# A change to a kernel

A Trainium2 kernel in raw Bass. Each change is traced through the code before it is run; then its result is given, and at the end why.

## The inputs

From the reference program:

~~~python
kernel_name = 'mk_adaln_d1_jaxref_r8_2f5bc7'
~~~

The reference program's inputs, by name, type and shape:

~~~text
L0_attn_x: float32 [16, 256, 128]
L0_attn_W_DQ: float32 [128, 32]
L0_attn_W_UQ: float32 [32, 128]
L0_attn_W_QR: float32 [32, 64]
L0_attn_W_DKV: float32 [128, 32]
L0_attn_W_UK: float32 [32, 128]
L0_attn_W_UV: float32 [32, 128]
L0_attn_W_KR: float32 [128, 4]
L0_attn_W_O: float32 [128, 128]
L0_ffn_norm_weight: float32 [128]
L0_ffn_router_weight: float32 [8, 128]
L0_ffn_gate_up_weight: float32 [8, 704, 128]
L0_ffn_down_weight: float32 [8, 128, 352]
L0_ffn_residual_alpha: float32 []
L0_c: float32 [16, 128]
L0_wmod: float32 [128, 768]
~~~

## The kernel

This version passes the check below. Parts that the changes do not touch are left out, as marked.

~~~python
import math
import numpy as np
import concourse.bass as bass
from concourse import mybir
from contextlib import ExitStack
B, S, D = 16, 256, 128
P = 128
T = S // P
H, DH, DR, DL = 16, 8, 4, 32
DQK = DH + DR
E, HID = 8, 352
HW = 3 * P
NT = B * T
NTOK = B * S
LN_EPS, RMS_EPS = 1e-5, 1e-6
SC = 1.0 / math.sqrt(DQK)
E_HI = float(np.exp(np.float32(80.0) * np.float32(SC)))
E_LO = float(np.exp(np.float32(-80.0) * np.float32(SC)))
HG = 8
QR = HG * DQK
NG = H // HG
COMBOS = [(0, 0), (0, 1), (1, 0), (0, 2), (2, 0), (1, 1)]
NC = len(COMBOS)
STAGES = (-2, -1, 0, 1, 2, 3)
KST = 96
NPAIR = H // 2
VW = 32
QBLK = NTOK // P + 1
QROWS = QBLK * P
DUMMY = E * QBLK
NBLK = (2 * NTOK) // P + E - 1
PAYW = D + 2
PADID = 1 << 20
C_ID, C_UT, C_ONE, C_MASK, C_TRIG, C_SIGN = 0, 128, 256, 384, 512, 1024
C_IOTA = C_SIGN + NG * QR
C_BASE0 = C_IOTA + E
C_ID0 = C_BASE0 + E
C_BLK = C_ID0 + 4
C_PAD = C_BLK + NBLK
CW = C_PAD + PAYW
W_A, W_B, W_QA, W_QB, W_K, W_V, W_O, W_R = 0, 128, 256, 448, 640, 832, 960, 1088
W_NW, W_AL, W_CT, WW = 1096, 1097, 1098, 1114
def adaln_kernel(nc, x, consts, wsmall, wmod, gup, down, out):
    fp32, bf16 = mybir.dt.float32, mybir.dt.bfloat16
    i32, u32 = mybir.dt.int32, mybir.dt.uint32
    ALU, ACT, AX = mybir.AluOpType, mybir.ActivationFunctionType, mybir.AxisListType
    queue = nc.dram_tensor("queue", [(DUMMY + 1) * P, PAYW], fp32).ap()
    ydram = nc.dram_tensor("ydram", [2 * NTOK, D], fp32).ap()
    qdram = nc.dram_tensor("qdram", [2, 3, QR, NG * S], bf16).ap()
    kdram = nc.dram_tensor("kdram", [2, 3, QR, NG * S], bf16).ap()
    modrow = nc.dram_tensor("modrow", [B, 5 * D], fp32).ap()
    ctx = ExitStack()
    with ctx:
        def sb(name, shape, dt=fp32):
            return ctx.enter_context(nc.sbuf_tensor(name, shape, dt))
        def sem(name):
            return ctx.enter_context(nc.semaphore(name))
        cst = sb("cst", [P, CW])
        ws = sb("ws", [P, WW])
        wm = sb("wm", [P, 6 * D])
        xall = sb("xall", [P, NT * D])
        gu = sb("gu", [P, E * 2 * HID])
        dn = sb("dn", [P, E * 3 * D])
# ... lines 64 to 68 left out
        rstd1 = sb("rstd1", [P, NT])
        shift1 = sb("shift1", [P, NT])
        tmp1 = sb("tmp1", [P, 2, NT])
        mhalf = sb("mhalf", [P, NT])
        epst = sb("epst", [P, 2 * T])
# ... lines 74 to 80 left out
        bc = sb("bc", [P, 2, 4 * D])
# ... lines 82 to 84 left out
        qs = sb("qs", [QR, 3, NG * S], bf16)
        ks = sb("ks", [QR, 3, NG * S], bf16)
        rq = sb("rq", [QR, NG * S])
        rk = sb("rk", [QR, NG * S])
        stq = sb("stq", [P, 2, H, S], bf16)
        stk = sb("stk", [P, 2, H, S], bf16)
        va = sb("va", [P, 2, T, H * VW])
        pt = sb("pt", [P, NPAIR, 2, 2 * S])
        ot = sb("ot", [P, 4, S])
        rden = sb("rden", [P, T, H])
        at = sb("at", [P, T, H * DH])
        aTs = sb("aTs", [P, S])
        wog = sb("wog", [P, D])
        st2 = sb("st2", [P, T, 6])
        mv2 = sb("mv2", [P, T, 2])
        ve2 = sb("ve2", [P, T])
        rstd2 = sb("rstd2", [P, T])
        t1 = sb("t1", [P, T, D])
        h2 = sb("h2", [P, T, D])
        gbh = sb("gbh", [P, T, D])
        h2Ts = sb("h2Ts", [P, S])
        sqj = sb("sqj", [P, D])
        ss = sb("ss", [P, T])
        ve3 = sb("ve3", [P, T])
        rstd3 = sb("rstd3", [P, T])
        pl = sb("pl", [P, 2, T, 2, PAYW])
# ... lines 111 to 123 left out
        dest = sb("dest", [P, 2, T * 2], u32)
        idf = sb("idf", [P, T * 2])
        SCB = [ctx.enter_context(nc.psum_tensor(f"SC{n}", [P, 2, 512], fp32)) for n in range(2)]
        OB, FA, FB, BK = (ctx.enter_context(nc.psum_tensor(n, [P, 512], fp32)) for n in ("OB", "FA", "FB", "BK"))
        ident = cst[:, C_ID:C_ID + P]
# ... lines 129 to 140 left out
        bc_in, scat = [s["bc_in0"], s["bc_in1"]], [s["scat0"], s["scat1"]]
        DMA = 16
        def need(eng, sm, value):
            if isinstance(value, int) and value <= 0:
                return
            eng.wait_ge(sm, value)
        def apart(eng):
            eng.wait_ge(s["cst_in"], DMA)
        def schedule(eng, emit):
            def stages(i):
                return [0 <= i - behind < B for behind in STAGES]
            for i in range(-2, 4):
                emit((0, i), *stages(i))
            with eng.Fori(2, 7) as j:
                emit((j, 0), *stages(4))
                emit((j, 1), *stages(5))
            for i in range(14, B + 3):
                emit((0, i), *stages(i))
        def batches(i):
            return [(i[0], i[1] - behind) for behind in STAGES]
        def num(b):
            return 2 * b[0] + b[1]
        def par(b):
            return b[1] % 2
        def half(b):
            return b[0] + b[1] // 2
        def xtile(b, t=0, n=T):
            if isinstance(b[0], int):
                return slice((num(b) * T + t) * D, (num(b) * T + t + n) * D)
            return bass.ds(b[0] * (2 * T * D) + (b[1] * T + t) * D, n * D)
        def col(b, n=1):
            if isinstance(b[0], int):
                return slice(num(b) * n, num(b) * n + n)
            return bass.ds(b[0] * (2 * n) + b[1] * n, n)
        first = ExitStack()
        block = first.enter_context(nc.Block())
        @block.sync
        def _(sp):
            xv = x.rearrange("b (t p) d -> p (b t) d", p=P)
            xs = xall[:, :].rearrange("p (n d) -> p n d", d=D)
            sp.dma_start(ws[:, :], wsmall).then_inc(s["ws_in"], DMA)
            sp.dma_start(wm[:, :], wmod).then_inc(s["wm_in"], DMA)
            for n in range(4):
                sp.dma_start(xs[:, 8 * n:8 * n + 8, :], xv[:, 8 * n:8 * n + 8, :]).then_inc(s["x_in"], DMA)
            sp.dma_start(cst[:, :], consts).then_inc(s["cst_in"], DMA)
            sp.dma_start(gu[:, :], gup).then_inc(s["w_in"], DMA)
            sp.dma_start(dn[:, :], down).then_inc(s["w_in"], DMA)
            sp.wait_ge(s["mrow_ready"], 1)
            sp.dma_start(modrow, mrow[:, :]).then_inc(s["modrow_out"], DMA)
            sp.wait_ge(s["cst_in"], DMA)
            sp.dma_start(queue[DUMMY * P:(DUMMY + 1) * P, :], cst[:, C_PAD:C_PAD + PAYW]).then_inc(s["dummy_out"], DMA)
            sp.wait_ge(s["modrow_out"], DMA)
            sp.wait_ge(s["z_stack"], 4)
            def load_bc(a):
                need(sp, s["base_ready"], num(a) - 1)
                src = modrow[col(a), 0:4 * D].to_broadcast([P, 4 * D])
                sp.dma_start(bc[:, par(a), :], src).then_inc(bc_in[par(a)], DMA)
            def part_out(parts, dram, arrived, ready, written, f):
                apart(sp)
                for r in ready:
                    need(sp, s[r], num(f) + 1)
                need(sp, s["pv_done"], 4 * num(f) - 7)
                sp.dma_start(dram[par(f)].rearrange("s q n -> q s n"), parts[:, :, :]).then_inc(s[written], DMA)
            def stack(dram, dst, arrived, written, side, f):
                need(sp, s[written], DMA * num(f) + DMA)
                need(sp, s["sc_done"], NPAIR * num(f) - NPAIR)
                for n, combo in enumerate(COMBOS):
                    sp.dma_start(dst[n * DQK:(n + 1) * DQK, par(f), :, :],
                                 dram[par(f), combo[side]].rearrange("(r h) (g n) -> r (h g) n", h=HG, g=NG))\
                      .then_inc(arrived[par(f)], DMA)
            def emit(i, front, vproj, attn, back, norm, route):
                f, v, a, r, u, q = batches(i)
                if front:
                    part_out(qs, qdram, stq_in, ("q1_ready", "q2_ready", "q3_ready"), "q_out", f)
                    part_out(ks, kdram, stk_in, ("k1_ready", "k2_ready", "k3_ready"), "k_out", f)
                if attn:
                    load_bc(a)
                if front:
                    stack(qdram, stq, stq_in, "q_out", 0, f)
                    stack(kdram, stk, stk_in, "k_out", 1, f)
            schedule(sp, emit)
        @block.tensor
        def _(pe):
# ... lines 224 to 236 left out
            def scores(a, p):
                if p == 0:
                    need(pe, stq_in[par(a)], (half(a) + 1) * (DMA * NC))
                    need(pe, stk_in[par(a)], (half(a) + 1) * (DMA * NC))
                need(pe, s["exp_done"], NPAIR * num(a) + (p - 1))
                for hh in range(2):
                    h = 2 * p + hh
                    dst = SCB[p % 2][:, hh, :]
                    mm(dst[:, 0:S], stk[0:KST, par(a), h, 0:P], stq[0:KST, par(a), h, 0:S], start=True, stop=True)
                    last = mm(dst[:, S:S + P], stk[0:KST, par(a), h, P:S], stq[0:KST, par(a), h, P:S],
                              start=True, stop=True)
                last.then_inc(s["sc_done"], 1)
# ... lines 249 to 261 left out
            def emit(i, front, vproj, attn, back, norm, route):
# ... lines 263 to 267 left out
                if route:
# ... lines 269 to 273 left out
                    R = FB[:, 0:3 * E]
# ... lines 275 to 370 left out
        @block.scalar
# ... lines 372 to 377 left out
            def exps(a, p):
                need(act, s["sc_done"], NPAIR * num(a) + (p + 1))
                need(act, s["pv_done"], 4 * num(a) + (p // 2 - 3))
                af(pt[:, p, :, 0:S + P], SCB[p % 2][:, :, 0:S + P], ACT.Exp, scale=SC)\
                    .then_inc(s["exp_done"], 1)
            def copy_out(a, hf):
                need(act, s["pv_done"], 4 * num(a) + (2 * hf + 2))
                need(act, s["ot_done"], num(a))
                af(ot[:, 2 * hf:2 * hf + 2, :].rearrange("p g n -> p (g n)"), OB[:, :], ACT.Copy)\
                    .then_inc(s["o_ready"], 1)
# ... lines 388 to 467 left out
        @block.vector
        def _(dve):
            V = nc.vector
# ... lines 471 to 522 left out
            def clip(a, p):
                need(dve, s["exp_done"], NPAIR * num(a) + (p + 1))
                diag = pt[:, p, :, :].rearrange("p h (n c) -> p (h n) c", c=2 * P)[:, :, 0:P]
                stt(out=diag, in0=diag, scalar=E_LO, in1=mask4[:, :, :], op0=ALU.max, op1=ALU.min)
                off = pt[:, p, :, P:2 * P]
                ts(off, off, E_LO, E_HI, ALU.max, ALU.min).then_inc(s["clip_done"], 1)
# ... lines 529 to 674 left out
        @block.gpsimd
        def _(pool):
            G = nc.gpsimd
            for st in (stq, stk):
                for par_ in range(2):
                    G.memset(st[64:KST, par_, :, :], 0.0).then_inc(s["z_stack"], 1)
            pool.wait_ge(s["z_stack"], 4)
            G.memset(epst[:, 0:T], LN_EPS)
            G.memset(epst[:, T:2 * T], RMS_EPS)
            G.memset(mhalf[:, :], -0.5).then_inc(s["z_half"], 1)
            G.memset(va[:, :, :, :], 1.0).then_inc(s["z_va"], 1)
            pool.wait_ge(s["z_half"], 1)
            pool.wait_ge(s["mv1_ready"], 1)
            G.tensor_tensor(rstd1[:, :], tmp1[:, 1, :], mhalf[:, :], ALU.pow).then_inc(s["rstd1_ready"], 1)
            def emit(i, front, vproj, attn, back, norm, route):
                f, v, a, r, u, q = batches(i)
                if norm:
                    need(pool, s["ss_ready"], 2 * num(u) + 2)
                    G.tensor_tensor(ve3[:, :], ss[:, :], epst[:, T:2 * T], ALU.add)\
                        .then_inc(s["ve3_ready"], 1)
                    need(pool, s["ve3_ready"], num(u) + 1)
                    need(pool, s["lg_ready"], num(u))
                    need(pool, s["pl_ready"], num(u))
                    G.tensor_tensor(rstd3[:, :], ve3[:, :], mhalf[:, 0:T], ALU.pow).then_inc(s["rstd3_ready"], 1)
                    for t in range(T):
                        last = G.tensor_tensor(gbh[:, t, :], h2[:, t, :], bc[:, par(u), 3 * D:4 * D], ALU.mult)
                    last.then_inc(s["gbh_ready"], 1)
                    need(pool, s["gbh_ready"], num(u) + 1)
                    G.tensor_tensor(xall[:, xtile(u)], xall[:, xtile(u)], gbh[:, :, :].rearrange("p t d -> p (t d)"),
                                    ALU.add).then_inc(s["base_ready"], 1)
                if back:
                    need(pool, bc_in[par(r)], (half(r) + 1) * DMA)
                    need(pool, s["wo_done"], num(r))
                    G.tensor_tensor(wog[:, :], ws[:, W_O:W_O + D], bc[:, par(r), 0:D], ALU.mult)\
                        .then_inc(s["wog_ready"], 1)
                if route:
                    apart(pool)
                    need(pool, s["dest_ready"], num(q) + 1)
                    need(pool, s["pl_ready"], num(q) + 1)
                    for t in range(T):
                        for k in range(2):
                            G.indirect_dma_start(
                                queue, bass.IndirectOffsetOnAxis(dest[:, par(q), 2 * t + k:2 * t + k + 1], 0),
                                pl[:, par(q), t, k, :], None).then_inc(scat[par(q)], DMA)
                if front:
                    need(pool, s["k2_ready"], num(f) + 1)
                    G.tensor_tensor(ks[:, 2, :], rk[:, :], ks[:, 1, :], ALU.subtract).then_inc(s["k3_ready"], 1)
                    need(pool, s["q2_ready"], num(f) + 1)
                    G.tensor_tensor(qs[:, 2, :], rq[:, :], qs[:, 1, :], ALU.subtract).then_inc(s["q3_ready"], 1)
                if back:
                    need(pool, s["mv2_ready"], num(r) + 1)
                    G.tensor_tensor(ve2[:, :], mv2[:, :, 1], epst[:, 0:T], ALU.add).then_inc(s["ve2_ready"], 1)
                    need(pool, s["ve2_ready"], num(r) + 1)
                    need(pool, s["h2_ready"], num(r))
                    G.tensor_tensor(rstd2[:, :], ve2[:, :], mhalf[:, 0:T], ALU.pow).then_inc(s["rstd2_ready"], 1)
            schedule(pool, emit)
        first.close()
        block = ctx.enter_context(nc.Block())
        NE1 = E - 1
        XBUF = 8
        UNR2 = XBUF
        M0, M1 = 2, (NBLK - 2) // UNR2
        cnt = sb("cnt", [P, E])
        cnti = sb("cnti", [P, E], i32)
        nbf = sb("nbf", [P, E])
        bend = sb("bend", [P, E])
        padi = sb("padi", [1, E], i32)
        wrow = sb("wrow", [P, E])
        ge = sb("ge", [1, NBLK, E])
        gw = sb("gw", [1, NBLK, NE1])
        bf_ = sb("bf_", [1, 3, NBLK])
        bi = sb("bi", [1, 2, NBLK], i32)
        xb = sb("xb", [P, XBUF, PAYW])
        xTs = sb("xTs", [P, 2, P])
        sg = sb("sg", [P, 2, HID])
        hid = sb("hid", [P, 2, HW])
        hTs = sb("hTs", [P, 2, HW])
        ysb = sb("ysb", [P, XBUF, D])
        gba = pt[:, 0:2, :, :].rearrange("p s h c -> p (s h c)").rearrange("p (b d) -> p b d", d=D)
        NCH = 8
        TCH = NT // NCH
        ybuf = [st[:, :, :, :].rearrange("p a h n -> p (a h n)").bitcast(fp32) for st in (stq, stk)]
        GUB, HB, XP, YP = SCB, (OB, FA), FB, BK
        names2 = """table_step table_ready pad_ready padded gu_ready gba_in xt_done xts_ready gu_done
            sg_ready hid_ready z_hid ht_done hts_ready y_done y_ready yin0 yin1 yin2 yin3 yin4 yin5 yin6 yin7
            sum1 sum2 sum3 out_done""".split()
        s.update({n: sem(n) for n in names2})
        xb_in = [sem(f"xb_in{n}") for n in range(XBUF)]
        yscat = [sem(f"yscat{n}") for n in range(XBUF)]
        def nb_(k):
            return UNR2 * k[0] + k[1]
        def slot(k):
            return k[1] % XBUF
        def uses(k):
            return k[0] + k[1] // XBUF
        def at_block(k):
            return slice(nb_(k), nb_(k) + 1) if isinstance(k[0], int) else bass.ds(k[0] * UNR2 + k[1], 1)
        def block_steps(eng, step):
            step((0, -2), True, False, False, False)
            step((0, -1), True, True, False, False)
            step((0, 0), True, True, True, False)
            for n in range(1, M0 * UNR2):
                step((0, n), True, True, True, True)
            with eng.Fori(M0, M1) as m:
                for n in range(UNR2):
                    step((m, n), True, True, True, True)
            for n in range(M1 * UNR2, NBLK - 2):
                step((0, n), True, True, True, True)
            step((0, NBLK - 2), False, True, True, True)
            step((0, NBLK - 1), False, False, True, True)
            step((0, NBLK), False, False, False, True)
        def plus(k, n):
            return (k[0], k[1] + n)
        @block.sync
        def _(sp):
            sp.wait_ge(s["pad_ready"], 1)
            for e in range(E):
                row = sp.value_load(padi[0:1, e:e + 1], min_val=0, max_val=DUMMY * P - P)
                sp.dma_start(queue[bass.ds(row, P), :], cst[:, C_PAD:C_PAD + PAYW]).then_inc(s["padded"], DMA)
            sp.wait_ge(scat[0], B // 2 * 4 * DMA)
            sp.wait_ge(scat[1], B // 2 * 4 * DMA)
            sp.wait_ge(s["dummy_out"], DMA)
            sp.wait_ge(s["padded"], E * DMA)
            sp.wait_ge(s["table_ready"], 1)
            def load(b):
                apart(sp)
                need(sp, yscat[slot(b)], uses(b) * DMA)
                row = sp.value_load(bi[0:1, 1, at_block(b)], min_val=0, max_val=DUMMY * P)
                sp.dma_start(xb[:, slot(b), :], queue[bass.ds(row, P), :]).then_inc(xb_in[slot(b)], DMA)
            for n in range(UNR2):
                load((0, n))
            gb_rows = modrow[:, 4 * D:5 * D].rearrange("(o b) d -> o b d", o=1)
            sp.dma_start(gba[:, :, :], gb_rows.to_broadcast([P, B, D])).then_inc(s["gba_in"], DMA)
            with sp.Fori(1, M1) as m:
                for n in range(UNR2):
                    load((m, n))
            for n in range(M1 * UNR2, NBLK):
                load((0, n))
            for n in range(XBUF):
                sp.wait_ge(yscat[n], (NBLK - n + XBUF - 1) // XBUF * DMA)
            yv = ydram.rearrange("(k n p) d -> p k n d", p=P, k=2)
            ov = out.rearrange("b (t p) d -> p (b t) d", p=P)
            for n in range(NCH):
                for k in range(2):
                    sp.dma_start(ybuf[k][:, n * TCH * D:(n + 1) * TCH * D].rearrange("p (t d) -> p t d", d=D),
                                 yv[:, k, n * TCH:(n + 1) * TCH, :]).then_inc(s[f"yin{n}"], DMA)
            for n in range(NCH):
                sp.wait_ge(s["sum3"], n + 1)
                sp.dma_start(ov[:, n * TCH:(n + 1) * TCH, :],
                             xall[:, n * TCH * D:(n + 1) * TCH * D].rearrange("p (t d) -> p t d", d=D))\
                  .then_inc(s["out_done"], DMA)
            sp.wait_ge(s["out_done"], NCH * DMA)
        @block.tensor
        def _(pe):
            mm = nc.tensor.matmul
            pe.wait_ge(s["table_ready"], 1)
            pe.wait_ge(s["gu_ready"], 1)
            pe.wait_ge(s["z_hid"], 1)
            REGS, LOADED = 8, 4
            experts = [pe.alloc_register(f"expert{n}") for n in range(REGS)]
            def load_experts(k):
                n = LOADED if not isinstance(k[0], int) else min(LOADED, NBLK - nb_(k))
                if n <= 0:
                    return
                at = slice(nb_(k), nb_(k) + n) if isinstance(k[0], int) else bass.ds(k[0] * UNR2 + k[1], n)
                pe.reg_load([experts[(k[1] + c) % REGS] for c in range(n)], bi[0:1, 0, at])
            def expert(b):
                return nc.snap(experts[b[1] % REGS]).with_bounds(min_val=0, max_val=E - 1)
            load_experts((0, 0))
            load_experts((0, LOADED - 3))
            def step(k, x, g, h, d):
                if g:
                    b = plus(k, 1)
                    need(pe, s["xts_ready"], nb_(b) + 1)
                    need(pe, s["hid_ready"], nb_(b) - 1)
                    e = expert(b)
                    for n in range(2):
                        last = mm(GUB[b[1] % 2][:, n, 0:HID], xTs[:, b[1] % 2, :],
                                  gu[:, bass.ds(e * (2 * HID) + n * HID, HID)], start=True, stop=True)
                    last.then_inc(s["gu_done"], 1)
                if x:
                    b = plus(k, 2)
                    need(pe, xb_in[slot(b)], (uses(b) + 1) * DMA)
                    need(pe, s["xts_ready"], nb_(b))
                    nc.tensor.transpose(XP[:, 0:P], xb[:, slot(b), 0:D], ident).then_inc(s["xt_done"], 1)
                if d:
                    b = plus(k, -1)
                    need(pe, s["hts_ready"], nb_(b) + 1)
                    need(pe, s["y_ready"], nb_(b))
                    e = expert(b)
                    for n in range(3):
                        last = mm(YP[:, 0:D], hTs[:, b[1] % 2, n * P:(n + 1) * P],
                                  dn[:, bass.ds(e * (3 * D) + n * D, D)], start=(n == 0), stop=(n == 2))
                    last.then_inc(s["y_done"], 1)
                if k[1] % LOADED == LOADED - 1 and k[1] > 0:
                    load_experts(plus(k, 2))
                if h:
                    need(pe, s["hid_ready"], nb_(k) + 1)
                    need(pe, s["hts_ready"], nb_(k) - 1)
                    for n in range(3):
                        last = nc.tensor.transpose(HB[k[1] % 2][:, n * P:(n + 1) * P],
                                                   hid[:, k[1] % 2, n * P:(n + 1) * P], ident)
                    last.then_inc(s["ht_done"], 1)
            block_steps(pe, step)
        @block.scalar
        def _(act):
            af = nc.scalar.activation
            act.wait_ge(s["w_in"], 2 * DMA)
            af(gu[:, :], gu[:, :], ACT.Copy, scale=ws[:, W_NW:W_NW + 1]).then_inc(s["gu_ready"], 1)
            def step(k, x, g, h, d):
                if g:
                    b = plus(k, 1)
                    need(act, s["gu_done"], nb_(b) + 1)
                    need(act, s["hid_ready"], nb_(b) - 1)
                    af(sg[:, b[1] % 2, :], GUB[b[1] % 2][:, 0, 0:HID], ACT.Silu).then_inc(s["sg_ready"], 1)
                if h:
                    need(act, s["ht_done"], nb_(k) + 1)
                    need(act, s["y_done"], nb_(k) - 1)
                    af(hTs[:, k[1] % 2, :], HB[k[1] % 2][:, 0:HW], ACT.Copy).then_inc(s["hts_ready"], 1)
            block_steps(act, step)
        @block.vector
        def _(dve):
            V = nc.vector
            tt, ts, stt, cp = V.tensor_tensor, V.tensor_scalar, V.scalar_tensor_tensor, V.tensor_copy
            steps = [0]
            def chain(ins):
                steps[0] += 1
                ins.then_inc(s["table_step"], 1)
                dve.wait_ge(s["table_step"], steps[0])
# ... lines 904 to 911 left out
            J = cst[0:1, C_BLK:C_BLK + NBLK]
# ... lines 913 to 926 left out
            def step(k, x, g, h, d):
                if x:
                    b = plus(k, 2)
                    need(dve, s["xt_done"], nb_(b) + 1)
                    need(dve, s["gu_done"], nb_(b) - 1)
                    cp(xTs[:, b[1] % 2, :], XP[:, 0:P]).then_inc(s["xts_ready"], 1)
                if g:
                    b = plus(k, 1)
                    need(dve, s["sg_ready"], nb_(b) + 1)
                    need(dve, s["ht_done"], nb_(b) - 1)
                    tt(hid[:, b[1] % 2, 0:HID], sg[:, b[1] % 2, :], GUB[b[1] % 2][:, 1, 0:HID], ALU.mult)\
                        .then_inc(s["hid_ready"], 1)
                if d:
                    b = plus(k, -1)
                    need(dve, s["y_done"], nb_(b) + 1)
                    need(dve, yscat[slot(b)], uses(b) * DMA)
                    ts(ysb[:, slot(b), :], YP[:, 0:D], xb[:, slot(b), D:D + 1], None, ALU.mult)\
                        .then_inc(s["y_ready"], 1)
# ... lines 945 to 957 left out
        def _(pool):
            G = nc.gpsimd
            below = G.to_reg(2 * NTOK - 2)
            bound = pool.alloc_register("bound")
            def step(k, x, g, h, d):
                if not d:
                    return
                b = plus(k, -1)
                need(pool, s["y_ready"], nb_(b) + 1)
                pool.reg_add(bound, below, 1)
                G.indirect_dma_start(ydram, bass.IndirectOffsetOnAxis(xb[:, slot(b), D + 1:D + 2].bitcast(u32), 0),
                                     ysb[:, slot(b), :], None, bounds_check=bound, oob_is_err=False)\
                 .then_inc(yscat[slot(b)], DMA)
            block_steps(pool, step)
            for n in range(NCH):
                pool.wait_ge(s["sum2"], n + 1)
                c0, c1 = n * TCH * D, (n + 1) * TCH * D
                G.tensor_tensor(xall[:, c0:c1], xall[:, c0:c1], ybuf[0][:, c0:c1], ALU.add).then_inc(s["sum3"], 1)
# ... lines 976 to 985 left out
    for n, row in enumerate((cos[0], sin[0], cos[1], sin[1])):
# ... lines 987 to 1039 left out
    dn = np.zeros((E, 3 * P, D), np.float32)
    dn[:, 0:HID, :] = a["L0_ffn_down_weight"].transpose(0, 2, 1)
    dn = np.ascontiguousarray(dn.reshape(E, 3, P, D).transpose(2, 0, 1, 3).reshape(P, E * 3 * D))
    return w, gup, dn
def kernel(**inputs):
# ... lines 1045 to 1047 left out
    w, gup, dn = host_layout(a)
# ... lines 1049 to 1051 left out
    args = [nc.dram_tensor(n, v.shape, mybir.dt.float32, kind="ExternalInput").ap() for n, v in arrays.items()]
    out = nc.dram_tensor("out", (B, S, D), mybir.dt.float32, kind="ExternalOutput").ap()
# ... lines 1054 to 1057 left out
~~~

## The check

Each version is built for the chip and then run in the instruction-level simulator with its race detector on. The run must end, and the outputs must be finite and agree with the reference within bounds. A version can fail by a data race, a semaphore race, a deadlock, NaN or inf, wrong values, a read of memory that it has not written, or a refusal by the build. The simulator fills memory that was never written with NaN and refuses most reads of bytes that still belong to an earlier tile.

## Change 1, to the kernel above

~~~diff
--- before.py
+++ after.py
@@ -172,8 +172,62 @@
             if isinstance(b[0], int):
                 return slice(num(b) * n, num(b) * n + n)
             return bass.ds(b[0] * (2 * n) + b[1] * n, n)
-        first = ExitStack()
-        block = first.enter_context(nc.Block())
+        NE1 = E - 1
+        XBUF = 8
+        UNR2 = XBUF
+        M0, M1 = 2, (NBLK - 2) // UNR2
+        cnt = sb("cnt", [P, E])
+        cnti = sb("cnti", [P, E], i32)
+        nbf = sb("nbf", [P, E])
+        bend = sb("bend", [P, E])
+        padi = sb("padi", [1, E], i32)
+        wrow = sb("wrow", [P, E])
+        ge = sb("ge", [1, NBLK, E])
+        gw = sb("gw", [1, NBLK, NE1])
+        bf_ = sb("bf_", [1, 3, NBLK])
+        bi = sb("bi", [1, 2, NBLK], i32)
+        xb = sb("xb", [P, XBUF, PAYW])
+        xTs = sb("xTs", [P, 2, P])
+        sg = sb("sg", [P, 2, HID])
+        hid = sb("hid", [P, 2, HW])
+        hTs = sb("hTs", [P, 2, HW])
+        ysb = sb("ysb", [P, XBUF, D])
+        gba = pt[:, 0:2, :, :].rearrange("p s h c -> p (s h c)").rearrange("p (b d) -> p b d", d=D)
+        NCH = 8
+        TCH = NT // NCH
+        ybuf = [st[:, :, :, :].rearrange("p a h n -> p (a h n)").bitcast(fp32) for st in (stq, stk)]
+        GUB, HB, XP, YP = SCB, (OB, FA), FB, BK
+        names2 = """table_step table_ready pad_ready padded gu_ready gba_in xt_done xts_ready gu_done
+            sg_ready hid_ready z_hid ht_done hts_ready y_done y_ready yin0 yin1 yin2 yin3 yin4 yin5 yin6 yin7
+            sum1 sum2 sum3 out_done""".split()
+        s.update({n: sem(n) for n in names2})
+        xb_in = [sem(f"xb_in{n}") for n in range(XBUF)]
+        yscat = [sem(f"yscat{n}") for n in range(XBUF)]
+        def nb_(k):
+            return UNR2 * k[0] + k[1]
+        def slot(k):
+            return k[1] % XBUF
+        def uses(k):
+            return k[0] + k[1] // XBUF
+        def at_block(k):
+            return slice(nb_(k), nb_(k) + 1) if isinstance(k[0], int) else bass.ds(k[0] * UNR2 + k[1], 1)
+        def block_steps(eng, step):
+            step((0, -2), True, False, False, False)
+            step((0, -1), True, True, False, False)
+            step((0, 0), True, True, True, False)
+            for n in range(1, M0 * UNR2):
+                step((0, n), True, True, True, True)
+            with eng.Fori(M0, M1) as m:
+                for n in range(UNR2):
+                    step((m, n), True, True, True, True)
+            for n in range(M1 * UNR2, NBLK - 2):
+                step((0, n), True, True, True, True)
+            step((0, NBLK - 2), False, True, True, True)
+            step((0, NBLK - 1), False, False, True, True)
+            step((0, NBLK), False, False, False, True)
+        def plus(k, n):
+            return (k[0], k[1] + n)
+        block = ctx.enter_context(nc.Block())
         @block.sync
         def _(sp):
             xv = x.rearrange("b (t p) d -> p (b t) d", p=P)
@@ -219,6 +273,47 @@
                     stack(qdram, stq, stq_in, "q_out", 0, f)
                     stack(kdram, stk, stk_in, "k_out", 1, f)
             schedule(sp, emit)
+            sp.wait_ge(s["pad_ready"], 1)
+            _, rows = nc.values_load_multi_w_load_instructions(
+                padi[0:1, :], engines=[mybir.EngineType.SP], min_val=0, max_val=DUMMY * P - P)
+            for row in rows:
+                sp.dma_start(queue[bass.ds(row, P), :], cst[:, C_PAD:C_PAD + PAYW]).then_inc(s["padded"], DMA)
+            sp.wait_ge(scat[0], B // 2 * 4 * DMA)
+            sp.wait_ge(scat[1], B // 2 * 4 * DMA)
+            sp.wait_ge(s["dummy_out"], DMA)
+            sp.wait_ge(s["padded"], E * DMA)
+            sp.wait_ge(s["table_ready"], 1)
+            def load(k, count):
+                first = nb_(k)
+                at = slice(first, first + count) if isinstance(k[0], int) else bass.ds(k[0] * UNR2, count)
+                apart(sp)
+                _, rows = nc.values_load_multi_w_load_instructions(
+                    bi[0:1, 1, at], engines=[mybir.EngineType.SP], min_val=0, max_val=DUMMY * P)
+                for n, row in enumerate(rows):
+                    b = plus(k, n)
+                    need(sp, yscat[slot(b)], uses(b) * DMA)
+                    sp.dma_start(xb[:, slot(b), :], queue[bass.ds(row, P), :]).then_inc(xb_in[slot(b)], DMA)
+            load((0, 0), UNR2)
+            sp.wait_ge(s["pv_done"], 4 * B)
+            gb_rows = modrow[:, 4 * D:5 * D].rearrange("(o b) d -> o b d", o=1)
+            sp.dma_start(gba[:, :, :], gb_rows.to_broadcast([P, B, D])).then_inc(s["gba_in"], DMA)
+            with sp.Fori(1, M1) as m:
+                load((m, 0), UNR2)
+            load((M1, 0), NBLK - M1 * UNR2)
+            for n in range(XBUF):
+                sp.wait_ge(yscat[n], (NBLK - n + XBUF - 1) // XBUF * DMA)
+            yv = ydram.rearrange("(k n p) d -> p k n d", p=P, k=2)
+            ov = out.rearrange("b (t p) d -> p (b t) d", p=P)
+            for n in range(NCH):
+                for k in range(2):
+                    sp.dma_start(ybuf[k][:, n * TCH * D:(n + 1) * TCH * D].rearrange("p (t d) -> p t d", d=D),
+                                 yv[:, k, n * TCH:(n + 1) * TCH, :]).then_inc(s[f"yin{n}"], DMA)
+            for n in range(NCH):
+                sp.wait_ge(s["sum3"], n + 1)
+                sp.dma_start(ov[:, n * TCH:(n + 1) * TCH, :],
+                             xall[:, n * TCH * D:(n + 1) * TCH * D].rearrange("p (t d) -> p t d", d=D))\
+                  .then_inc(s["out_done"], DMA)
+            sp.wait_ge(s["out_done"], NCH * DMA)
         @block.tensor
         def _(pe):
             mm = nc.tensor.matmul
@@ -368,6 +463,61 @@
                                   ws[:, W_V:W_V + P], start=True, stop=True)
                     last.then_inc(s["v_done"], 1)
             schedule(pe, emit)
+            mm = nc.tensor.matmul
+            pe.wait_ge(s["table_ready"], 1)
+            pe.wait_ge(s["gu_ready"], 1)
+            pe.wait_ge(s["exp_done"], NPAIR * B)
+            pe.wait_ge(s["o_ready"], 2 * B)
+            pe.wait_ge(s["rk_ready"], B)
+            pe.wait_ge(s["bank_free"], B)
+            pe.wait_ge(s["lg_ready"], B)
+            pe.wait_ge(s["z_hid"], 1)
+            REGS, LOADED = 8, 4
+            experts = [pe.alloc_register(f"expert{n}") for n in range(REGS)]
+            def load_experts(k):
+                n = LOADED if not isinstance(k[0], int) else min(LOADED, NBLK - nb_(k))
+                if n <= 0:
+                    return
+                at = slice(nb_(k), nb_(k) + n) if isinstance(k[0], int) else bass.ds(k[0] * UNR2 + k[1], n)
+                pe.reg_load([experts[(k[1] + c) % REGS] for c in range(n)], bi[0:1, 0, at])
+            def expert(b):
+                return nc.snap(experts[b[1] % REGS]).with_bounds(min_val=0, max_val=E - 1)
+            load_experts((0, 0))
+            load_experts((0, LOADED - 3))
+            def step(k, x, g, h, d):
+                if g:
+                    b = plus(k, 1)
+                    need(pe, s["xts_ready"], nb_(b) + 1)
+                    need(pe, s["hid_ready"], nb_(b) - 1)
+                    e = expert(b)
+                    for n in range(2):
+                        last = mm(GUB[b[1] % 2][:, n, 0:HID], xTs[:, b[1] % 2, :],
+                                  gu[:, bass.ds(e * (2 * HID) + n * HID, HID)], start=True, stop=True)
+                    last.then_inc(s["gu_done"], 1)
+                if x:
+                    b = plus(k, 2)
+                    need(pe, xb_in[slot(b)], (uses(b) + 1) * DMA)
+                    need(pe, s["xts_ready"], nb_(b))
+                    nc.tensor.transpose(XP[:, 0:P], xb[:, slot(b), 0:D], ident).then_inc(s["xt_done"], 1)
+                if d:
+                    b = plus(k, -1)
+                    need(pe, s["hts_ready"], nb_(b) + 1)
+                    need(pe, s["y_ready"], nb_(b))
+                    e = expert(b)
+                    for n in range(3):
+                        last = mm(YP[:, 0:D], hTs[:, b[1] % 2, n * P:(n + 1) * P],
+                                  dn[:, bass.ds(e * (3 * D) + n * D, D)], start=(n == 0), stop=(n == 2))
+                    last.then_inc(s["y_done"], 1)
+                if k[1] % LOADED == LOADED - 1 and k[1] > 0:
+                    load_experts(plus(k, 2))
+                if h:
+                    need(pe, s["hid_ready"], nb_(k) + 1)
+                    need(pe, s["hts_ready"], nb_(k) - 1)
+                    for n in range(3):
+                        last = nc.tensor.transpose(HB[k[1] % 2][:, n * P:(n + 1) * P],
+                                                   hid[:, k[1] % 2, n * P:(n + 1) * P], ident)
+                    last.then_inc(s["ht_done"], 1)
+            block_steps(pe, step)
         @block.scalar
         def _(act):
             af = nc.scalar.activation
@@ -465,6 +615,20 @@
                     af(va[:, par(v), :, :].rearrange("p t (h v) -> p (t h) v", v=VW)[:, :, 0:DH],
                        FB[:, 0:S].rearrange("p (n v) -> p n v", v=DH), ACT.Copy).then_inc(s["v_ready"], 1)
             schedule(act, emit)
+            af = nc.scalar.activation
+            act.wait_ge(s["w_in"], 2 * DMA)
+            af(gu[:, :], gu[:, :], ACT.Copy, scale=ws[:, W_NW:W_NW + 1]).then_inc(s["gu_ready"], 1)
+            def step(k, x, g, h, d):
+                if g:
+                    b = plus(k, 1)
+                    need(act, s["gu_done"], nb_(b) + 1)
+                    need(act, s["hid_ready"], nb_(b) - 1)
+                    af(sg[:, b[1] % 2, :], GUB[b[1] % 2][:, 0, 0:HID], ACT.Silu).then_inc(s["sg_ready"], 1)
+                if h:
+                    need(act, s["ht_done"], nb_(k) + 1)
+                    need(act, s["y_done"], nb_(k) - 1)
+                    af(hTs[:, k[1] % 2, :], HB[k[1] % 2][:, 0:HW], ACT.Copy).then_inc(s["hts_ready"], 1)
+            block_steps(act, step)
         @block.vector
         def _(dve):
             V = nc.vector
@@ -672,228 +836,6 @@
                 if attn:
                     clip(a, 7)
             schedule(dve, emit)
-        @block.gpsimd
-        def _(pool):
-            G = nc.gpsimd
-            for st in (stq, stk):
-                for par_ in range(2):
-                    G.memset(st[64:KST, par_, :, :], 0.0).then_inc(s["z_stack"], 1)
-            pool.wait_ge(s["z_stack"], 4)
-            G.memset(epst[:, 0:T], LN_EPS)
-            G.memset(epst[:, T:2 * T], RMS_EPS)
-            G.memset(mhalf[:, :], -0.5).then_inc(s["z_half"], 1)
-            G.memset(va[:, :, :, :], 1.0).then_inc(s["z_va"], 1)
-            pool.wait_ge(s["z_half"], 1)
-            pool.wait_ge(s["mv1_ready"], 1)
-            G.tensor_tensor(rstd1[:, :], tmp1[:, 1, :], mhalf[:, :], ALU.pow).then_inc(s["rstd1_ready"], 1)
-            def emit(i, front, vproj, attn, back, norm, route):
-                f, v, a, r, u, q = batches(i)
-                if norm:
-                    need(pool, s["ss_ready"], 2 * num(u) + 2)
-                    G.tensor_tensor(ve3[:, :], ss[:, :], epst[:, T:2 * T], ALU.add)\
-                        .then_inc(s["ve3_ready"], 1)
-                    need(pool, s["ve3_ready"], num(u) + 1)
-                    need(pool, s["lg_ready"], num(u))
-                    need(pool, s["pl_ready"], num(u))
-                    G.tensor_tensor(rstd3[:, :], ve3[:, :], mhalf[:, 0:T], ALU.pow).then_inc(s["rstd3_ready"], 1)
-                    for t in range(T):
-                        last = G.tensor_tensor(gbh[:, t, :], h2[:, t, :], bc[:, par(u), 3 * D:4 * D], ALU.mult)
-                    last.then_inc(s["gbh_ready"], 1)
-                    need(pool, s["gbh_ready"], num(u) + 1)
-                    G.tensor_tensor(xall[:, xtile(u)], xall[:, xtile(u)], gbh[:, :, :].rearrange("p t d -> p (t d)"),
-                                    ALU.add).then_inc(s["base_ready"], 1)
-                if back:
-                    need(pool, bc_in[par(r)], (half(r) + 1) * DMA)
-                    need(pool, s["wo_done"], num(r))
-                    G.tensor_tensor(wog[:, :], ws[:, W_O:W_O + D], bc[:, par(r), 0:D], ALU.mult)\
-                        .then_inc(s["wog_ready"], 1)
-                if route:
-                    apart(pool)
-                    need(pool, s["dest_ready"], num(q) + 1)
-                    need(pool, s["pl_ready"], num(q) + 1)
-                    for t in range(T):
-                        for k in range(2):
-                            G.indirect_dma_start(
-                                queue, bass.IndirectOffsetOnAxis(dest[:, par(q), 2 * t + k:2 * t + k + 1], 0),
-                                pl[:, par(q), t, k, :], None).then_inc(scat[par(q)], DMA)
-                if front:
-                    need(pool, s["k2_ready"], num(f) + 1)
-                    G.tensor_tensor(ks[:, 2, :], rk[:, :], ks[:, 1, :], ALU.subtract).then_inc(s["k3_ready"], 1)
-                    need(pool, s["q2_ready"], num(f) + 1)
-                    G.tensor_tensor(qs[:, 2, :], rq[:, :], qs[:, 1, :], ALU.subtract).then_inc(s["q3_ready"], 1)
-                if back:
-                    need(pool, s["mv2_ready"], num(r) + 1)
-                    G.tensor_tensor(ve2[:, :], mv2[:, :, 1], epst[:, 0:T], ALU.add).then_inc(s["ve2_ready"], 1)
-                    need(pool, s["ve2_ready"], num(r) + 1)
-                    need(pool, s["h2_ready"], num(r))
-                    G.tensor_tensor(rstd2[:, :], ve2[:, :], mhalf[:, 0:T], ALU.pow).then_inc(s["rstd2_ready"], 1)
-            schedule(pool, emit)
-        first.close()
-        block = ctx.enter_context(nc.Block())
-        NE1 = E - 1
-        XBUF = 8
-        UNR2 = XBUF
-        M0, M1 = 2, (NBLK - 2) // UNR2
-        cnt = sb("cnt", [P, E])
-        cnti = sb("cnti", [P, E], i32)
-        nbf = sb("nbf", [P, E])
-        bend = sb("bend", [P, E])
-        padi = sb("padi", [1, E], i32)
-        wrow = sb("wrow", [P, E])
-        ge = sb("ge", [1, NBLK, E])
-        gw = sb("gw", [1, NBLK, NE1])
-        bf_ = sb("bf_", [1, 3, NBLK])
-        bi = sb("bi", [1, 2, NBLK], i32)
-        xb = sb("xb", [P, XBUF, PAYW])
-        xTs = sb("xTs", [P, 2, P])
-        sg = sb("sg", [P, 2, HID])
-        hid = sb("hid", [P, 2, HW])
-        hTs = sb("hTs", [P, 2, HW])
-        ysb = sb("ysb", [P, XBUF, D])
-        gba = pt[:, 0:2, :, :].rearrange("p s h c -> p (s h c)").rearrange("p (b d) -> p b d", d=D)
-        NCH = 8
-        TCH = NT // NCH
-        ybuf = [st[:, :, :, :].rearrange("p a h n -> p (a h n)").bitcast(fp32) for st in (stq, stk)]
-        GUB, HB, XP, YP = SCB, (OB, FA), FB, BK
-        names2 = """table_step table_ready pad_ready padded gu_ready gba_in xt_done xts_ready gu_done
-            sg_ready hid_ready z_hid ht_done hts_ready y_done y_ready yin0 yin1 yin2 yin3 yin4 yin5 yin6 yin7
-            sum1 sum2 sum3 out_done""".split()
-        s.update({n: sem(n) for n in names2})
-        xb_in = [sem(f"xb_in{n}") for n in range(XBUF)]
-        yscat = [sem(f"yscat{n}") for n in range(XBUF)]
-        def nb_(k):
-            return UNR2 * k[0] + k[1]
-        def slot(k):
-            return k[1] % XBUF
-        def uses(k):
-            return k[0] + k[1] // XBUF
-        def at_block(k):
-            return slice(nb_(k), nb_(k) + 1) if isinstance(k[0], int) else bass.ds(k[0] * UNR2 + k[1], 1)
-        def block_steps(eng, step):
-            step((0, -2), True, False, False, False)
-            step((0, -1), True, True, False, False)
-            step((0, 0), True, True, True, False)
-            for n in range(1, M0 * UNR2):
-                step((0, n), True, True, True, True)
-            with eng.Fori(M0, M1) as m:
-                for n in range(UNR2):
-                    step((m, n), True, True, True, True)
-            for n in range(M1 * UNR2, NBLK - 2):
-                step((0, n), True, True, True, True)
-            step((0, NBLK - 2), False, True, True, True)
-            step((0, NBLK - 1), False, False, True, True)
-            step((0, NBLK), False, False, False, True)
-        def plus(k, n):
-            return (k[0], k[1] + n)
-        @block.sync
-        def _(sp):
-            sp.wait_ge(s["pad_ready"], 1)
-            for e in range(E):
-                row = sp.value_load(padi[0:1, e:e + 1], min_val=0, max_val=DUMMY * P - P)
-                sp.dma_start(queue[bass.ds(row, P), :], cst[:, C_PAD:C_PAD + PAYW]).then_inc(s["padded"], DMA)
-            sp.wait_ge(scat[0], B // 2 * 4 * DMA)
-            sp.wait_ge(scat[1], B // 2 * 4 * DMA)
-            sp.wait_ge(s["dummy_out"], DMA)
-            sp.wait_ge(s["padded"], E * DMA)
-            sp.wait_ge(s["table_ready"], 1)
-            def load(b):
-                apart(sp)
-                need(sp, yscat[slot(b)], uses(b) * DMA)
-                row = sp.value_load(bi[0:1, 1, at_block(b)], min_val=0, max_val=DUMMY * P)
-                sp.dma_start(xb[:, slot(b), :], queue[bass.ds(row, P), :]).then_inc(xb_in[slot(b)], DMA)
-            for n in range(UNR2):
-                load((0, n))
-            gb_rows = modrow[:, 4 * D:5 * D].rearrange("(o b) d -> o b d", o=1)
-            sp.dma_start(gba[:, :, :], gb_rows.to_broadcast([P, B, D])).then_inc(s["gba_in"], DMA)
-            with sp.Fori(1, M1) as m:
-                for n in range(UNR2):
-                    load((m, n))
-            for n in range(M1 * UNR2, NBLK):
-                load((0, n))
-            for n in range(XBUF):
-                sp.wait_ge(yscat[n], (NBLK - n + XBUF - 1) // XBUF * DMA)
-            yv = ydram.rearrange("(k n p) d -> p k n d", p=P, k=2)
-            ov = out.rearrange("b (t p) d -> p (b t) d", p=P)
-            for n in range(NCH):
-                for k in range(2):
-                    sp.dma_start(ybuf[k][:, n * TCH * D:(n + 1) * TCH * D].rearrange("p (t d) -> p t d", d=D),
-                                 yv[:, k, n * TCH:(n + 1) * TCH, :]).then_inc(s[f"yin{n}"], DMA)
-            for n in range(NCH):
-                sp.wait_ge(s["sum3"], n + 1)
-                sp.dma_start(ov[:, n * TCH:(n + 1) * TCH, :],
-                             xall[:, n * TCH * D:(n + 1) * TCH * D].rearrange("p (t d) -> p t d", d=D))\
-                  .then_inc(s["out_done"], DMA)
-            sp.wait_ge(s["out_done"], NCH * DMA)
-        @block.tensor
-        def _(pe):
-            mm = nc.tensor.matmul
-            pe.wait_ge(s["table_ready"], 1)
-            pe.wait_ge(s["gu_ready"], 1)
-            pe.wait_ge(s["z_hid"], 1)
-            REGS, LOADED = 8, 4
-            experts = [pe.alloc_register(f"expert{n}") for n in range(REGS)]
-            def load_experts(k):
-                n = LOADED if not isinstance(k[0], int) else min(LOADED, NBLK - nb_(k))
-                if n <= 0:
-                    return
-                at = slice(nb_(k), nb_(k) + n) if isinstance(k[0], int) else bass.ds(k[0] * UNR2 + k[1], n)
-                pe.reg_load([experts[(k[1] + c) % REGS] for c in range(n)], bi[0:1, 0, at])
-            def expert(b):
-                return nc.snap(experts[b[1] % REGS]).with_bounds(min_val=0, max_val=E - 1)
-            load_experts((0, 0))
-            load_experts((0, LOADED - 3))
-            def step(k, x, g, h, d):
-                if g:
-                    b = plus(k, 1)
-                    need(pe, s["xts_ready"], nb_(b) + 1)
-                    need(pe, s["hid_ready"], nb_(b) - 1)
-                    e = expert(b)
-                    for n in range(2):
-                        last = mm(GUB[b[1] % 2][:, n, 0:HID], xTs[:, b[1] % 2, :],
-                                  gu[:, bass.ds(e * (2 * HID) + n * HID, HID)], start=True, stop=True)
-                    last.then_inc(s["gu_done"], 1)
-                if x:
-                    b = plus(k, 2)
-                    need(pe, xb_in[slot(b)], (uses(b) + 1) * DMA)
-                    need(pe, s["xts_ready"], nb_(b))
-                    nc.tensor.transpose(XP[:, 0:P], xb[:, slot(b), 0:D], ident).then_inc(s["xt_done"], 1)
-                if d:
-                    b = plus(k, -1)
-                    need(pe, s["hts_ready"], nb_(b) + 1)
-                    need(pe, s["y_ready"], nb_(b))
-                    e = expert(b)
-                    for n in range(3):
-                        last = mm(YP[:, 0:D], hTs[:, b[1] % 2, n * P:(n + 1) * P],
-                                  dn[:, bass.ds(e * (3 * D) + n * D, D)], start=(n == 0), stop=(n == 2))
-                    last.then_inc(s["y_done"], 1)
-                if k[1] % LOADED == LOADED - 1 and k[1] > 0:
-                    load_experts(plus(k, 2))
-                if h:
-                    need(pe, s["hid_ready"], nb_(k) + 1)
-                    need(pe, s["hts_ready"], nb_(k) - 1)
-                    for n in range(3):
-                        last = nc.tensor.transpose(HB[k[1] % 2][:, n * P:(n + 1) * P],
-                                                   hid[:, k[1] % 2, n * P:(n + 1) * P], ident)
-                    last.then_inc(s["ht_done"], 1)
-            block_steps(pe, step)
-        @block.scalar
-        def _(act):
-            af = nc.scalar.activation
-            act.wait_ge(s["w_in"], 2 * DMA)
-            af(gu[:, :], gu[:, :], ACT.Copy, scale=ws[:, W_NW:W_NW + 1]).then_inc(s["gu_ready"], 1)
-            def step(k, x, g, h, d):
-                if g:
-                    b = plus(k, 1)
-                    need(act, s["gu_done"], nb_(b) + 1)
-                    need(act, s["hid_ready"], nb_(b) - 1)
-                    af(sg[:, b[1] % 2, :], GUB[b[1] % 2][:, 0, 0:HID], ACT.Silu).then_inc(s["sg_ready"], 1)
-                if h:
-                    need(act, s["ht_done"], nb_(k) + 1)
-                    need(act, s["y_done"], nb_(k) - 1)
-                    af(hTs[:, k[1] % 2, :], HB[k[1] % 2][:, 0:HW], ACT.Copy).then_inc(s["hts_ready"], 1)
-            block_steps(act, step)
-        @block.vector
-        def _(dve):
             V = nc.vector
             tt, ts, stt, cp = V.tensor_tensor, V.tensor_scalar, V.scalar_tensor_tensor, V.tensor_copy
             steps = [0]
@@ -956,6 +898,60 @@
                 last.then_inc(s["sum2"], 1)
         @block.gpsimd
         def _(pool):
+            G = nc.gpsimd
+            for st in (stq, stk):
+                for par_ in range(2):
+                    G.memset(st[64:KST, par_, :, :], 0.0).then_inc(s["z_stack"], 1)
+            pool.wait_ge(s["z_stack"], 4)
+            G.memset(epst[:, 0:T], LN_EPS)
+            G.memset(epst[:, T:2 * T], RMS_EPS)
+            G.memset(mhalf[:, :], -0.5).then_inc(s["z_half"], 1)
+            G.memset(va[:, :, :, :], 1.0).then_inc(s["z_va"], 1)
+            pool.wait_ge(s["z_half"], 1)
+            pool.wait_ge(s["mv1_ready"], 1)
+            G.tensor_tensor(rstd1[:, :], tmp1[:, 1, :], mhalf[:, :], ALU.pow).then_inc(s["rstd1_ready"], 1)
+            def emit(i, front, vproj, attn, back, norm, route):
+                f, v, a, r, u, q = batches(i)
+                if norm:
+                    need(pool, s["ss_ready"], 2 * num(u) + 2)
+                    G.tensor_tensor(ve3[:, :], ss[:, :], epst[:, T:2 * T], ALU.add)\
+                        .then_inc(s["ve3_ready"], 1)
+                    need(pool, s["ve3_ready"], num(u) + 1)
+                    need(pool, s["lg_ready"], num(u))
+                    need(pool, s["pl_ready"], num(u))
+                    G.tensor_tensor(rstd3[:, :], ve3[:, :], mhalf[:, 0:T], ALU.pow).then_inc(s["rstd3_ready"], 1)
+                    for t in range(T):
+                        last = G.tensor_tensor(gbh[:, t, :], h2[:, t, :], bc[:, par(u), 3 * D:4 * D], ALU.mult)
+                    last.then_inc(s["gbh_ready"], 1)
+                    need(pool, s["gbh_ready"], num(u) + 1)
+                    G.tensor_tensor(xall[:, xtile(u)], xall[:, xtile(u)], gbh[:, :, :].rearrange("p t d -> p (t d)"),
+                                    ALU.add).then_inc(s["base_ready"], 1)
+                if back:
+                    need(pool, bc_in[par(r)], (half(r) + 1) * DMA)
+                    need(pool, s["wo_done"], num(r))
+                    G.tensor_tensor(wog[:, :], ws[:, W_O:W_O + D], bc[:, par(r), 0:D], ALU.mult)\
+                        .then_inc(s["wog_ready"], 1)
+                if route:
+                    apart(pool)
+                    need(pool, s["dest_ready"], num(q) + 1)
+                    need(pool, s["pl_ready"], num(q) + 1)
+                    for t in range(T):
+                        for k in range(2):
+                            G.indirect_dma_start(
+                                queue, bass.IndirectOffsetOnAxis(dest[:, par(q), 2 * t + k:2 * t + k + 1], 0),
+                                pl[:, par(q), t, k, :], None).then_inc(scat[par(q)], DMA)
+                if front:
+                    need(pool, s["k2_ready"], num(f) + 1)
+                    G.tensor_tensor(ks[:, 2, :], rk[:, :], ks[:, 1, :], ALU.subtract).then_inc(s["k3_ready"], 1)
+                    need(pool, s["q2_ready"], num(f) + 1)
+                    G.tensor_tensor(qs[:, 2, :], rq[:, :], qs[:, 1, :], ALU.subtract).then_inc(s["q3_ready"], 1)
+                if back:
+                    need(pool, s["mv2_ready"], num(r) + 1)
+                    G.tensor_tensor(ve2[:, :], mv2[:, :, 1], epst[:, 0:T], ALU.add).then_inc(s["ve2_ready"], 1)
+                    need(pool, s["ve2_ready"], num(r) + 1)
+                    need(pool, s["h2_ready"], num(r))
+                    G.tensor_tensor(rstd2[:, :], ve2[:, :], mhalf[:, 0:T], ALU.pow).then_inc(s["rstd2_ready"], 1)
+            schedule(pool, emit)
             G = nc.gpsimd
             below = G.to_reg(2 * NTOK - 2)
             bound = pool.alloc_register("bound")
~~~

### Trace

1. The diff, hunk by hunk.
- Hunk 1: the second-phase tensors (`cnt` to `ysb`), the aliases `gba` (on `pt`), `ybuf` (on `stq`, `stk`), `GUB, HB, XP, YP = SCB, (OB, FA), FB, BK`, the semaphores and helpers move ahead of one single `nc.Block()`.
- Hunk 2: the second SP program follows `schedule(sp, emit)`. `value_load` becomes `values_load_multi_w_load_instructions`, `load` takes a count, and `sp.wait_ge(s["pv_done"], 4 * B)` is added before the `gba` DMA.
- Hunk 3: the second PE program is appended, with new waits on `exp_done`, `o_ready`, `rk_ready`, `bank_free`, `lg_ready`.
- Hunk 4: the second ACT program is appended, with no new wait.
- Hunk 5: `first.close()` and the second block go; the second DVE program follows `schedule(dve, emit)`.
- Hunk 6: the first Pool program is placed ahead of the second, with no new wait.

2. What goes with the block boundary. The change adds waits exactly where phase 2 reuses phase-1 memory, so the boundary is taken as the former ordering point. Each phase-1 to phase-2 dependency now has to be covered by a wait, a chain of waits or an explicit drain, PE's own in-order matmuls apart.

3. Space. The tensors were already entered on `ctx` and `first` held only the block. The SBUF, PSUM and semaphore totals are unchanged.

4. Does `load` cover the same blocks? NBLK = 8192/128 + 7 = 71 and M1 = 69 // 8 = 8.
- `load((0, 0), 8)`: `at` = 0:8, blocks 0 to 7, `uses` = 0, so `need` emits nothing.
- m = 1: `ds(8, 8)`, blocks 8 to 15, `yscat[n]` ≥ 16. m = 7: blocks 56 to 63, ≥ 112.
- `load((8, 0), 7)`: slice 64:71, slots 0 to 6, `uses` = 8, wait 128. The old call for block 64 gave `uses` = 0 + 64//8 = 8 as well.
All 71 blocks are loaded with the old thresholds. `bi` is read after `table_ready`, `padi` after `pad_ready`. Eight rows are now live in registers at once; the Trainium skill does not say how many registers SP has.

5. Can the `gba` DMA overwrite `pt[:, 0:2]` too early? The writers of `pt` are `exps` and `clip`; the reader is `values`, which is left out. `copy_out(a, 1)` waits for `pv_done` ≥ 4·15 + 4 = 64 on the last batch, so 64 = `4 * B` is the final count. The new wait is reachable and holds the DMA until the last increment of `pv_done`.

6. The PSUM banks.
- `SCB`: last reader is `exps`, which increments `exp_done` 8 times a batch, 128 in all. PE waits for `NPAIR * B` = 128.
- `OB`: `copy_out` increments `o_ready` for hf = 0 and 1, 32 in all. PE waits for `2 * B` = 32.
- `FA`, `FB`, `BK`: waits on `rk_ready`, `bank_free`, `lg_ready` at 16. Their incrementing lines are left out, except that Pool's `need(pool, s["lg_ready"], num(u))` counts one per batch.
- ACT's read of `FB` that increments `v_ready` precedes, on ACT's FIFO queue, the `gu` copy whose `gu_ready` PE awaits before its first transpose into `XP`.
The printed bank users are covered by those waits.

7. `ybuf` over `stq` and `stk`. The `yin` DMAs follow the final `yscat` waits. Chain: `yscat` ← `y_ready` ← `y_done` ← PE matmuls. The Trainium skill, TensorE: Matmul & The Clock Gate, states that matmuls start and end in program order. The last `scores` matmul has therefore ended, and PE had waited on `stq_in` and `stk_in` at full count ahead of it. This alias is ordered.

8. The pad DMAs against the scatters into `queue`. The writers:
- Pool, phase 1: `G.indirect_dma_start(queue, ... dest[:, par(q), ...], pl[...]).then_inc(scat[par(q)], DMA)`, four per batch. Each parity reaches 8·4·16 = 512 = `B // 2 * 4 * DMA`.
- SP, phase 2: `sp.dma_start(queue[bass.ds(row, P), :], cst[:, C_PAD:C_PAD + PAYW]).then_inc(s["padded"], DMA)`.
The order on SP is: `wait_ge(s["pad_ready"], 1)`, the eight pad DMAs, and only then `wait_ge(scat[0], ...)` and `wait_ge(scat[1], ...)`. Is anything else between the scatters and the pad writes? `pad_ready` comes from DVE's table code, left out. In the passing version that code ran behind the boundary, and hunk 5 adds no wait to it. SP's own phase-1 waits (`base_ready` ≥ 14 in `load_bc(15)`, `sc_done`, `pv_done`, `q_out`) involve no `scat`. The scatters of batch 15 are issued at i = 18, after `dest_ready` ≥ 16, and may still be in flight when DVE raises `pad_ready`. The Trainium skill, DMA: Bandwidth & Descriptors, states that only the completion semaphore orders DMAs. So the two sets of writes are unordered.
Do they touch the same bytes? That depends on `padi`, whose computation is left out. The bound `max_val=DUMMY * P - P` = 33664 = 263·128, the last block of expert 7, and QBLK = 33 holds one block beyond the 32 that 4096 tokens can fill. If the pad starts at the first free row (base + count), its 128 rows lie past every scattered row and the writes are disjoint. A block-aligned start before the count would overwrite real tokens, which the passing version cannot be doing after its scatters. The pad rows are thus disjoint from all scattered rows, and the missing order has no shared byte to act on. The `xb` loads follow `scat`, `dummy_out` and `padded` at full count.

9. `xall` on Pool. The last phase-1 write is `G.tensor_tensor(xall[:, xtile(u)], ...).then_inc(s["base_ready"], 1)` for batch 15 at i = 17. The phase-2 access is `G.tensor_tensor(xall[:, c0:c1], xall[:, c0:c1], ybuf[0][:, c0:c1], ALU.add)` after `sum2`; chunk 7 covers tiles 28 to 31, batches 14 and 15. Who waits for `base_ready`? The only printed wait is `need(sp, s["base_ready"], num(a) - 1)`, at most 14, covering batches 0 to 13. Increments 15 and 16 have no printed waiter, and the change adds none. Elsewhere this kernel puts a wait between dependent Pool instructions: `need(pool, s["gbh_ready"], num(u) + 1)`, `ve3_ready`, `ve2_ready`. After the batch-15 write Pool issues only DMAs: at i = 17 `route` for batch 14, at i = 18 `route` for batch 15, then the `ydram` scatters. Their semaphores signal that DMA data landed, not that the earlier `tensor_tensor` completed. No printed chain leads from the completion of that write to the read in chunk 7. In time the gap is long, yet no semaphore states the order: a same-engine read after write on `xall` with nothing between.

10. DVE table code and ACT. The table reads routing counts left by phase-1 instructions; the lines are left out, and only `chain` is visible. The `gu` copy reads `ws[:, W_NW]` and waits on `w_in` = 32; ACT's phase-1 waits on `ws_in` are left out. Neither can be closed or opened from the printed lines.

11. Weighing. Counts, thresholds and space hold (steps 3 to 7), and the pad writes are disjoint (step 8). The one dependency that lost its ordering on the printed lines is the Pool write of `xall` for batches 14 and 15 against the final Pool add, with `base_ready` never awaited above 14. It holds on every schedule. The unseen DVE table reads could add an earlier race of the same kind. A refusal over registers or the new load call ranks lower. The forecast is a data race, with a pass possible if the issue of later Pool DMAs counts as ordered behind that write.

Verdict before the run: it fails with a data race (chance of passing: 42 in 100).

### Result

The version failed with a data race.

~~~text
RaceCondition: Single-core race (core 0)
READ(xall) without proper synchronization with prior op WRITE(xall) which is Pool instruction #230, but this READ is only synchronized with Pool instructions through #229.
Prior Instruction I-6353 :  PL TensorTensor wait:S[gbh_ready]>=16 out=[dt.float32@xall_set+3840:[[4096, 128], [1, 256]]] in=[dt.float32@xall_set+3840:[[4096, 128], [1, 256]], dt.float32@gbh_set:[[256, 128], [1, 256]]] op=AluOpType.add  update:S[base_ready]++1
Current Instruction I-6517 :  PL TensorTensor wait:S[sum2]>=8 out=[dt.float32@xall_set+3584:[[4096, 128], [1, 512]]] in=[dt.float32@xall_set+3584:[[4096, 128], [1, 512]], dt.float32@stq_set+3584:[[4096, 128], [1, 512]]] op=AluOpType.add  update:S[sum3]++1
~~~

## Trying a fix

Step 9 found it. Pool instruction #230, I-6353, is batch 15's add, which raises `base_ready` to 16; I-6517 is chunk 7's add. The `gbh_ready` wait orders Pool only through #229, so batch 14 is covered. Pool needs `base_ready` at `B` before its final adds.

~~~diff
--- before.py
+++ after.py
@@ -966,4 +966,5 @@
                  .then_inc(yscat[slot(b)], DMA)
             block_steps(pool, step)
+            pool.wait_ge(s["base_ready"], B)
             for n in range(NCH):
                 pool.wait_ge(s["sum2"], n + 1)
~~~

The new wait names the increment of I-6353 itself, so every phase-1 add into `xall` is complete before the final adds. Pool issues all sixteen increments earlier in its own program, so the wait can be met, and no memory or semaphore is added. The failing read was in the last chunk, after the table code and the block loop had run. The remaining risk is a hidden race in that chunk's write or in the `out` DMAs. Chance of passing: 93 in 100.

The patched version passed the check.

The pass confirms that one wait on Pool closes the reported race and that no further race, such as one on chunk 7's write or the `out` DMAs, lay behind it; the patched version was not run on a chip. The patch cures the fault in the checker's terms: it waits for the very increment of the unordered add. It keeps the merged block, and since Pool itself issued all sixteen increments earlier, it ties Pool to no other engine. No other printed place needs the same wait.

## Why change 1 failed

A read must be ordered behind an earlier write by a wait or an explicit drain that covers that write's completion, even when both stand on one engine's queue. The rule comes from the message, which counts how far Pool is synchronized with its own instructions. Before the change, `first.close()` stood between the two adds and supplied that order.

Likely only the checker objects (chip not run). The Trainium skill, GPSIMD Engine Reference, places the stale-read hazard on partitions that a different Q7 core wrote, whereas here each core rereads its own 16 partitions.

The trace in hindsight. Step 9 decided it, naming both accesses and the wait capped at 14.

Step 9 says "Pool issues only DMAs" after the write: false, the seven adds of chunks 0 to 6 also precede chunk 7. Steps 9 and 11 count batch 14 as exposed too: only batch 15 is, since Pool's own `gbh_ready` wait for batch 15 comes after batch 14's add and covers it. Step 2 says the change adds waits "exactly where phase 2 reuses phase-1 memory": false, `xall` is carried into phase 2 and `stq` and `stk` are reused as `ybuf`, with no wait added for either. The `ybuf` alias was ordered by an existing chain; the last `xall` add was not.

The result settles step 11's doubt: later Pool DMAs do not order that write. The patched version's pass shows that the build accepts the eight-row loads and that the checker reports nothing on the pad DMAs or table reads.

Steps 5, 6, 8 and 10 rested on left-out lines; step 2's barrier and step 8's disjoint pad rows were inferred.

To carry over. When two `nc.Block()` phases are merged, list every buffer that both phases use and that either phase writes, same-engine pairs included. Check that a wait, a chain of waits or an explicit drain covers the last phase-1 access to each that shares bytes with a phase-2 access, one of the two being a write (two PE matmuls in one row tile apart), since pipelined waits such as `num(a) - 1` stop short of the last batch.
